# A change to a kernel

A Trainium2 kernel in raw Bass. Each change is traced through the code before it is run; then its result is given, and at the end why.

## The inputs

From the reference program:

~~~python
kernel_name = 'mk_seq_preln_d2_jaxref_r8_2e0dbc'
~~~

The reference program's inputs, by name, type and shape:

~~~text
L0_attn_x: float32 [4, 1024, 128]
L0_attn_Wq: float32 [128, 128]
L0_attn_bq: float32 [128]
L0_attn_Wk: float32 [128, 128]
L0_attn_bk: float32 [128]
L0_attn_Wv: float32 [128, 128]
L0_attn_bv: float32 [128]
L0_attn_Wo: float32 [128, 128]
L0_attn_bo: float32 [128]
L0_ffn_Wr: float32 [128, 8]
L0_ffn_br: float32 [8]
L0_ffn_W1: float32 [8, 128, 128]
L0_ffn_b1: float32 [8, 128]
L0_ffn_W2: float32 [8, 128, 128]
L0_ffn_b2: float32 [8, 128]
L1_attn_Wq: float32 [128, 128]
L1_attn_Wk: float32 [128, 128]
L1_ffn_weight: float32 [128, 128]
L1_ffn_disha: float32 [64, 128]
~~~

## The kernel

This version passes the check below. Parts that the changes do not touch are left out, as marked.

~~~python
from collections import deque
from contextlib import ExitStack
import numpy as np
import concourse.bass as bass
from concourse import mybir
F32 = mybir.dt.float32
BF16 = mybir.dt.bfloat16
U32 = mybir.dt.uint32
ALU = mybir.AluOpType
ACT = mybir.ActivationFunctionType
AX = mybir.AxisListType
P = 128
B, S, D = 4, 1024, 128
H, HD = 16, 8
E, CAP = 8, B * S // 8
TILES = B * S // P
CH = 4
CW = CH * P
# ... lines 19 to 22 left out
KB = S // P
QC = S // CW
# ... lines 25 to 28 left out
AROWS = NPROD * HD + BIASROWS
SROWS = AROWS + MAXROWS
FILL = -3.0e38
# ... lines 32 to 37 left out
def constants():
# ... lines 39 to 53 left out
    after = np.stack([np.where(k > r + 64 * a, FILL, 0.0) for a in range(2)], 1)
    ahead = np.stack([np.where(r + 64 * a > k, FILL, 0.0) for a in range(2)], 1)
    at = np.arange(P) % 32
# ... lines 57 to 60 left out
    return {
# ... lines 62 to 71 left out
        "c_rank": np.tile((E - np.arange(E)).astype(np.float32), (P, 1)),
    }
def attention_units():
    out = []
    for slot, c in enumerate(range(QC - 1, -1, -1)):
        last = CH * (c + 1)
        mixed = [kb for pair in zip(range(last // 2), range(last - 1, last // 2 - 1, -1)) for kb in pair]
# ... lines 79 to 92 left out
UNITS = attention_units()
NU = len(UNITS)
FIRST = [min(u for u in range(NU) if UNITS[u][0] == s) for s in range(QC)]
# ... lines 96 to 101 left out
RING = 3
NPROBS = 4
VGROUP = 1
# ... lines 105 to 110 left out
EARLY_TIME = {"moments": ("dve", 1500), "power": ("pool", 1750), "scales": ("pool", 1000), "normal": ("pool", 800),
# ... lines 112 to 121 left out
def plan():
# ... lines 123 to 130 left out
    head, turn, held = 0, 0, [0] * RING
    exps_done, probs_done, pv_end, o_end, cut_end, rows_end = {}, {}, {}, {}, {}, {}
    order, exps_end, turn_use = [], {}, {}
    while s_todo or a_todo or v_todo or t_todo:
        ways = []
        if s_todo:
            n, u, heads = s_todo[0]
            g, slot = n * NU + u, UNITS[u][0]
            if (n, slot) in rows_end and (g < NPROBS or g - NPROBS in pv_end):
# ... lines 140 to 150 left out
                ready = max([ring_free[i] for i in banks] + [rows_end[n, slot] if u in FIRST else 0])
# ... lines 152 to 156 left out
        if v_todo:
            n, u = v_todo[0]
            if (n, u + VGROUP - 1) in probs_done:
                ready = max(probs_done[n, u + i] for i in range(VGROUP))
                if u in FIRST:
                    ready = max(ready, o_end.get(n * QC + UNITS[u][0] - 1, 0))
# ... lines 163 to 199 left out
        elif kind == "V":
# ... lines 201 to 214 left out
            for name in EARLY_AT.get(tick, []) if 0 <= b < EARLY else []:
                order.append(("E", n, name, b, int(name in EARLY_AT.get(tick - 1, []))))
                engine, time = EARLY_TIME.get(name, (None, 0))
# ... lines 218 to 228 left out
            elif name:
                order.append(("E", n, name, 0, c))
                engine, time = EARLY_TIME[name]
# ... lines 232 to 245 left out
def build(nc, x, Wq, bq, Wk, bk, Wv, bv, Wo, bo, Wr, br, W1, b1, W2, b2, W1q, W1k, Wf, disha, consts, out):
    ctx = ExitStack()
    with ctx:
        def sb(name, shape, dt=F32):
            return ctx.enter_context(nc.sbuf_tensor(name, shape, dt))
        def sem(name):
            return ctx.enter_context(nc.semaphore(name))
        bank2 = [ctx.enter_context(nc.psum_tensor(f"bank2_{i}", [P, 2 * CW], F32)) for i in range(2)]
        ring = ctx.enter_context(nc.psum_tensor("ring", [P, RING * CW], F32))
# ... lines 255 to 265 left out
        ident = sb("ident", [P, P])
# ... lines 267 to 297 left out
        o_in = [sem(f"o_in{b}") for b in range(B)]
# ... lines 299 to 304 left out
        def load_later_weights(queue):
# ... lines 306 to 315 left out
            for dst, src in loads:
                queue.dma_start(dst, src).then_inc(wts_in, 16)
# ... lines 318 to 326 left out
        x_in = [sem(f"x_in{b}") for b in range(B)]
        xres_in, fill_in, slots_clear = sem("xres_in"), sem("fill_in"), sem("slots_clear")
        scale = 1.0 / float(np.sqrt(np.float32(HD)))
# ... lines 330 to 333 left out
        NBUF = H // GH
# ... lines 335 to 337 left out
        parts_out = [sem(f"parts_out{b}") for b in range(B)]
# ... lines 339 to 343 left out
        def load_operands(sp, n):
# ... lines 345 to 347 left out
            for h in range(2):
                rows = slice(64 * h, 64 * h + HD * NPROD)
                for c in range(QC):
                    sp.dma_start(q_op[rows, buf, c, :, :],
                                 q_dram[n, h, :, :, :, CW * c:CW * c + CW].rearrange("j p d s -> (p d) j s")).then_inc(op_in[buf], 16)
# ... lines 353 to 367 left out
        with att:
# ... lines 369 to 371 left out
            mv = asb("mv0", [P, B, KB, 2])
            ve = asb("ve0", [P, B, KB])
            rs = asb("rs0", [P, B, KB])
            nt = asb("nt0", [P, 2, KB])
# ... lines 376 to 394 left out
            def prepare_sync(sp):
# ... lines 396 to 401 left out
                for h in range(2):
                    sp.dma_start(q_op[64 * h + HD * NPROD:64 * h + AROWS, :, :, :, :].rearrange("r n c p f -> r (n c p f)"),
                                 consts["c_qrows"].bitcast(BF16)[h]).then_inc(const_in, 16)
                    sp.dma_start(k_op[64 * h + HD * NPROD:64 * h + SROWS, :, :, :].rearrange("r n p s -> r (n p) s"),
                                 consts["c_krows"].bitcast(BF16).unsqueeze(1)
                                 .to_broadcast([BIASROWS + MAXROWS, 2 * NBUF, S])).then_inc(const_in, 16)
# ... lines 408 to 429 left out
            def load_residuals(sp, s):
                if s == 0:
                    sp.wait_ge(parts_out[B - 1], 16 * NSTORE)
# ... lines 433 to 451 left out
            def prepare_vector(dve):
# ... lines 453 to 457 left out
                def moments(b):
                    dve.wait_ge(x_in[b], 16)
                    for i in range(KB):
                        last = nc.vector.bn_stats(stats[:, b, i, :], xn[:, KB * b + i, :])
                    link(last)
                    for i in range(KB):
                        last = nc.vector.bn_aggr(mv[:, b, i, :], stats[:, b, i, :])
                    link(last)
                    nc.vector.tensor_scalar_add(ve[:, b, :], mv[:, b, :, 1], EPS).then_inc(var_ready, 1)
                def scales(b):
# ... lines 468 to 472 left out
                    nc.vector.scalar_tensor_tensor(nm[:, b, :], mv[:, b, :, 0], -1.0, r,
                                                   ALU.mult, ALU.mult).then_inc(moments_ready, 1)
# ... lines 475 to 481 left out
                def cut(k):
# ... lines 483 to 492 left out
                    for i in range(CH):
                        t = CH * k + i
                        dst = v_all[:, 4 * (t // KB):4 * (t // KB) + 4, t % KB, :, 0:HD]
# ... lines 496 to 540 left out
            def prepare_scalar(act):
                act.dma_start(ident[:, :], consts["c_ident"]).then_inc(w_in, 16)
# ... lines 543 to 550 left out
                nc.scalar.mul(bsc[:, 0:1], bqc[:, :], scale).then_inc(bias_ready, 1)
# ... lines 552 to 558 left out
                def norm_rows(k):
                    b = k // 2
                    act.wait_ge(moments_ready, b + 1)
                    for u in range(CH * k, CH * k + CH):
                        last = nc.scalar.activation(xn[:, u, :], xn[:, u, :], ACT.Identity,
                                                    bias=nm[:, b, u % KB:u % KB + 1],
                                                    scale=rs[:, b, u % KB:u % KB + 1])
                    last.then_inc(xn_by_act, 1)
                take(0)
                for k in range(CHUNKS):
# ... lines 569 to 573 left out
                    for z, ps in enumerate((psQ, psK)):
# ... lines 575 to 580 left out
                        nc.scalar.activation(parts[k // 2][:, z, 0, to], ps[k % 2], ACT.Identity,
                                             bias=bsc[:, z:z + 1], scale=sc).then_inc(hi_ready, 1)
# ... lines 583 to 595 left out
            psS = ring[:, :].rearrange("p (k f) -> p k f", k=RING)
# ... lines 597 to 599 left out
            def _(sp):
                def rows_of_maxima(n, slot):
                    c = QC - 1 - slot
                    sp.wait_ge(ring_read, TURN[n, slot])
                    for h in range(2):
                        for m in range(MAXROWS):
                            r = (h * MAXROWS + m) * 2 * CH
                            dst = q_op[64 * h + AROWS + m:64 * h + AROWS + m + 1, n % NBUF, c, :, :]
# ... lines 608 to 612 left out
                def load_reciprocals(b):
# ... lines 614 to 619 left out
                    sp.dma_start(r["rdb"], rden_dram[b].unsqueeze(0).to_broadcast([HD, H, S])).then_inc(rdb_in, 16)
# ... lines 621 to 660 left out
            def _(pe):
# ... lines 662 to 690 left out
                def turn_maxima(n, slot, use):
                    bank, free, _ = use
                    if free:
                        pe.wait_ge(ring_read, free)
# ... lines 695 to 698 left out
                def scores(n, u, heads, use):
                    slot, c, kb, q0, w, diag = UNITS[u]
                    buf = n % NBUF
                    bank0, free, _ = use
                    if u in FIRST:
                        pe.wait_ge(m_in[slot], 16 * NMIN * (n + 1))
                    if free:
                        pe.wait_ge(ring_read, free)
# ... lines 707 to 734 left out
                for kind, n, *args in ORDER:
# ... lines 736 to 743 left out
                    elif kind == "E" and args[0] == "project":
# ... lines 745 to 747 left out
                        if free:
                            pe.wait_ge(ring_read, free)
# ... lines 750 to 783 left out
            def _(act):
                def exps(n, u, heads, use):
# ... lines 786 to 792 left out
                    dst = probs[:, u % NPROBS, h0:h0 + len(heads), pairs[0]:pairs[-1] + 1, 0:w]
                    nc.scalar.activation(dst, src, ACT.Exp).then_inc(ring_read, 1)
                def maxima_rows(n, slot, use):
# ... lines 796 to 799 left out
                    nc.scalar.copy(mrows[:, slot, :], psS[0:NROW, bank, :].bitcast(BF16)[:, 0:P]).then_inc(ring_read, 1)
# ... lines 801 to 807 left out
                for kind, n, *args in ORDER:
# ... lines 809 to 814 left out
                    elif kind == "E" and args[0] == "project":
                        _, b, c, (bank, _, turn) = args
                        act.wait_ge(ring_fill, turn)
                        nc.scalar.copy(r["st"][:, c, :], psS[:, bank, :]).then_inc(ring_read, 1)
            @block.gpsimd
            def _(pool):
                links = [0]
                def mask(n, u):
                    pool.wait_ge(ring_read, EXPS_END[n, u])
                    tri = probs[:, u % NPROBS, :, :, 0:P].rearrange("p h j q -> p (h j) q")
                    nc.gpsimd.affine_select(out=tri, in_=tri, compare_op=ALU.is_ge, fill=0.0, base=0,
                                            pattern=[[0, GH], [1, P]], channel_multiplier=-1).then_inc(masked, 1)
                def cut_maxima(n, slot):
# ... lines 828 to 831 left out
                    first = neg_max[:, n % 2, slot, 0, :, :, :].rearrange("p h j t -> p h (j t)")
                    hi, mid = mparts[:, slot, :, 0, :], mparts[:, slot, :, 1, :]
                    if slot == 0:
                        pool.wait_ge(low_ready, n + 1)
                        first = low_max[:, n % 2, :, :]
                    nc.gpsimd.tensor_copy(hi, first).then_inc(cut_chain, 1)
                    links[0] += 1
                    pool.wait_ge(cut_chain, links[0])
                    nc.gpsimd.tensor_tensor(mid, first, hi, ALU.subtract).then_inc(cut_ready, 1)
                def add_bias(b, c):
# ... lines 842 to 846 left out
                    nc.gpsimd.tensor_tensor(x1, x1, w["bob"][:, :].unsqueeze(1).to_broadcast([P, CH, D]),
                                            ALU.add).then_inc(xb_ready, 1)
                def divide(b, c):
# ... lines 850 to 852 left out
                    nc.gpsimd.tensor_tensor(ot[:, b, to], ot[:, b, to], r["rdb"][:, to], ALU.mult).then_inc(at_ready, 1)
                def add_projected(c, turn):
# ... lines 855 to 857 left out
                    nc.gpsimd.tensor_tensor(x1, x1, r["st"][:, c, :].rearrange("p (i d) -> p i d", i=CH), ALU.add).then_inc(x1_ready, 1)
# ... lines 859 to 872 left out
                for kind, n, *args in ORDER:
# ... lines 874 to 877 left out
                    elif kind == "E":
# ... lines 879 to 886 left out
                        elif name == "normal":
                            last = nc.gpsimd.tensor_scalar(r["xn2"][:, c, :], rows[:, c, X1:X1 + D], r["mv2"][:, c, 0:1],
                                                           r["nt2"][:, 1, c:c + 1], ALU.subtract, ALU.mult)
                            if c % CH == CH - 1:
                                last.then_inc(xn2_ready, 1)
                        elif name == "bias":
# ... lines 893 to 898 left out
        later_stages(nc, ctx, sb, sem, w, dict(
            rows=rows, ot=ot, den=den, ident=ident, half_pow=half_pow, banks=half + [b0, b1_, b2_, b3],
            wts_in=wts_in, o_in=o_in, xb_ready=xb_ready, rden_ready=rden_ready, n_later=NLATER,
            slots_clear=slots_clear, slots_dram=slots_dram, x1_dram=x1_dram, y_dram=y_dram, router=router, place_counts=place_counts,
# ... lines 903 to 911 stand in the diff
            followers[a].append(i)
    rank = {}
    def height(i):
# ... lines 915 to 933 stand in the diff
    items = {("reciprocal", 0): ("dve", 960, LANDED, []), ("fold", 0): ("dve", 900, 1500, [])}
    group = {k: g for g, ks in enumerate(GROUPS) for k in ks}
    K0 = QC * EARLY
    for k in range(CHUNKS):
        if k >= K0:
            items["rb", k] = ("pe", 1400, 0, [("reciprocal", 0)] + [("divide", k - 1)] * (k > K0))
            items["divide", k] = ("dve", 650, 0, [("rb", k)])
        items["project", k] = ("pe", 1350, 0, [("divide", k)] * (k >= K0) + [("add", k - 4)] * (k >= 4))
        items["add", k] = ("dve", 2300, 0, [("project", k)])
        items["apply", k] = ("act", 1700, 0, [("scales", group[k])])
        items["turned", k] = ("pe", 1250, 0, [("apply", k)] + [("take", k - 2)] * (k >= 2))
        items["columns", k] = ("act", 600, 0, [("turned", k)] + [("logits", k - 2)] * (k >= 2))
        items["logits", k] = ("pe", 1300, 0, [("columns", k)])
        items["take", k] = ("dve", 220, 0, [("logits", k)])
    for g, ks in enumerate(GROUPS):
        items["power", g] = ("pool", 250 + 780 * len(ks), 0, [("add", ks[-1])])
        items["scales", g] = ("dve", 800, 0, [("power", g)])
    for r in range(B):
        items["choose", r] = ("dve", 2000, 0, [("take", QC * r + QC - 1)])
        items["exps", r] = ("act", 280, 0, [("choose", r)])
        items["counts", r] = ("pe", 1200, 0, [("choose", r), ("fold", 0)] + [("place", r - 1)] * (r > 0))
        items["place", r] = ("dve", 2100, 0, [("counts", r), ("exps", r)])
# ... lines 956 to 962 left out
    for _, _, _, after in items.values():
# ... lines 964 to 966 left out
class Router:
# ... lines 968 to 973 left out
    def moments(self, dve, k):
        nc, r, rows = self.nc, self.r, self.rows
        for u in range(CH * k, CH * k + CH):
            last = nc.vector.bn_stats(r["stats2"][:, u, :], rows[:, u, X1:X1 + D])
        self.link(dve, last)
        for u in range(CH * k, CH * k + CH):
            last = nc.vector.bn_aggr(r["mv2"][:, u, :], r["stats2"][:, u, :])
        self.link(dve, last)
        c = slice(CH * k, CH * k + CH)
        nc.vector.tensor_scalar_add(r["ve2"][:, c], r["mv2"][:, c, 1], EPS).then_inc(self.sems["ve2_ready"], 1)
    def choose(self, dve, b):
# ... lines 985 to 992 left out
        self.link(dve, nc.vector.tensor_tensor(hot[:, c, :], hot[:, c, :], w["rank"][:, :].unsqueeze(1).to_broadcast([P, n, E]), ALU.mult))
# ... lines 994 to 996 left out
        if b < EARLY:
            by_expert = hot[:, c, :].rearrange("p u e -> p e u")
            if b == 0:
                self.link(dve, nc.vector.tensor_reduce(seen[:, 1, :], by_expert, AX.X, ALU.add))
            else:
                self.link(dve, nc.vector.tensor_reduce(more, by_expert, AX.X, ALU.add))
                self.link(dve, nc.vector.tensor_tensor(seen[:, b + 1, :], seen[:, b, :], more, ALU.add))
            self.link(dve, nc.vector.tensor_copy(seenb[:, b + 1, :], seen[:, b + 1, :]))
    def place(self, dve, b, counts):
# ... lines 1006 to 1009 left out
        nc.vector.tensor_reduce(col[:, 2, c], ex[:, c, :], AX.X, ALU.add)
        self.link(dve, nc.vector.tensor_tensor(pos[:, c, :], counts, hot[:, c, :], ALU.mult))
        nc.vector.reciprocal(col[:, 3, c], col[:, 2, c])
        self.link(dve, nc.vector.tensor_reduce(col[:, 4, c], pos[:, c, :], AX.X, ALU.add))
        self.link(dve, nc.vector.tensor_scalar(col[:, 5, c], col[:, 4, c], float(CAP), None, ALU.is_lt))
        nc.vector.tensor_tensor(gate[:, c], col[:, 5, c], col[:, 3, c], ALU.mult)
        self.link(dve, nc.vector.tensor_scalar(col[:, 1, c], col[:, 1, c], -float(CAP), float(CAP * E + NOWHERE), ALU.mult, ALU.add))
        self.link(dve, nc.vector.tensor_tensor(col[:, 4, c], col[:, 4, c], col[:, 1, c], ALU.add))
        self.link(dve, nc.vector.scalar_tensor_tensor(col[:, 4, c], col[:, 5, c], -float(NOWHERE), col[:, 4, c], ALU.mult, ALU.add))
        nc.vector.tensor_copy(self.rows[:, c, GATE], gate[:, c])
# ... lines 1020 to 1037 stand in the diff
        shared[k] for k in ("rows", "ot", "den", "ident", "half_pow", "banks", "slots_dram", "x1_dram", "y_dram"))
    wts_in, o_in, xb_ready, rden_ready, n_later, slots_clear = (
        shared[k] for k in ("wts_in", "o_in", "xb_ready", "rden_ready", "n_later", "slots_clear"))
    wo, wr, brb, rank, sel, incl, ones = (w[k] for k in ("wo", "wr", "brb", "rank", "sel", "incl", "ones"))
# ... lines 1042 to 1048 stand in the diff
    router, place_counts = shared["router"], shared["place_counts"]
    back = sb("back", [P, TILES], U32)
    es = rows[:, :, :].rearrange("p (e a) f -> p e a f", a=CH)
    xgt, hid = sb("xgt", [P, 2, CW]), sb("hid", [P, 2, CW])
    yb = sb("yb", [P, 2, CH, D])
    ye = sb("ye", [P, E, CH, D])
    x2 = xn2
    stats, mv = sb("stats1", [P, 2, TILES, 6]), sb("mv1", [P, 2, TILES, 2])
    ve, rs, nt = sb("ve1", [P, 2, TILES]), sb("rs1", [P, 2, TILES]), sb("nt1", [P, 2, 2, TILES])
    XE, DEEP = 4, 2
    xe = sb("xe", [P, XE, CH, D + 4])
# ... lines 1060 to 1066 stand in the diff
    t2_psum, xt2_ready, lg_psum, lg_taken, pos_psum, row_by_dve = (
        sem(n) for n in ("t2_psum", "xt2_ready", "lg_psum", "lg_taken", "pos_psum", "row_by_dve"))
    at_ready, x1_ready, x1_out, ve2_ready, pw2_ready, xn2_ready = (
# ... lines 1070 to 1072 left out
    es_in = [sem(f"es_in{e}") for e in range(E)]
    g_psum, xgt_ready, z_psum, hid_ready, y_psum, yb_ready, ye_ready, y_out = (
        sem(n) for n in ("g_psum", "xgt_ready", "z_psum", "hid_ready", "y_psum", "yb_ready", "ye_ready", "y_out"))
# ... lines 1076 to 1086 stand in the diff
    psProj, psRb, psT2 = banks[0:4], banks[6], banks[4:6]
    psFold = psPos = banks[7]
    psBack = banks[6]
# ... lines 1090 to 1092 left out
    def _(sp):
        for k in range(CHUNKS):
            sp.wait_ge(x1_ready, k + 1)
            sp.dma_start(x1_dram[CW * k:CW * k + CW, :].rearrange("(u p) d -> p u d", p=P),
                         rows[:, CH * k:CH * k + CH, X1:X1 + D]).then_inc(x1_out, 16)
        sp.wait_ge(x1_out, 16 * CHUNKS)
        for j in range(CHUNKS):
# ... lines 1100 to 1103 left out
            for q in range(B):
                src = x1_dram[S * q:S * q + S, :].rearrange("(u t) d -> t u d", t=32)
                sp.dma_start(x2[32 * q:32 * q + 32, CH * j:CH * j + CH, :], src[:, CH * j:CH * j + CH, :]).then_inc(x2_in[j], 16)
        sp.wait_ge(scattered, 16 * TILES)
# ... lines 1108 to 1113 left out
        for j in range(CHUNKS):
            sp.wait_ge(res_ready, j + 1)
            for q in range(B):
                dst = out[q].rearrange("(u t) d -> t u d", t=32)[:, CH * j:CH * j + CH, :]
                sp.dma_start(dst, res[32 * q:32 * q + 32, j % 2, :, :]).then_inc(res_out[j % 2], 16)
        for i in range(2):
            sp.wait_ge(res_out[i], 16 * B * CHUNKS // 2)
    @block.gpsimd
    def _(pool):
# ... lines 1123 to 1127 left out
        def send_rows(u):
            if u < TILES - CH:
                pool.wait_ge(row_ready, u + 1)
            else:
                pool.wait_ge(row_by_dve, u - (TILES - CH) + 1)
# ... lines 1133 to 1135 left out
        def fetch(j):
# ... lines 1137 to 1139 left out
            pool.wait_ge(x2_in[j], 16 * B)
            for u in range(CH * j, CH * j + CH):
                nc.gpsimd.indirect_dma_start(
                    out=x2[:, u, :], out_offset=None, in_=y_dram,
                    in_offset=bass.IndirectOffsetOnAxis(ap=back[:, u:u + 1], axis=0),
                    bounds_check=E * CAP - 1, oob_is_err=False).then_inc(y_in[j], 16)
        def root(z, j):
# ... lines 1147 to 1156 stand in the diff
                power(i)
            elif name == "send":
                send_rows(i)
        for name, j in LAST_ORDER:
            if name == "g":
# ... lines 1162 to 1169 stand in the diff
    def _(dve):
        chain = [0]
        def link(ins):
# ... lines 1173 to 1175 left out
        def divide(k):
            c = k - K0
            dve.wait_ge(rb_psum, c + 1)
            nc.vector.tensor_tensor(at[:, c, :], ot[:, EARLY, CW * c:CW * c + CW], psRb, ALU.mult).then_inc(at_ready, 1)
        def add(k):
# ... lines 1181 to 1184 left out
            nc.vector.tensor_tensor(x1, x1, psProj[k % 4].rearrange("p (i d) -> p i d", i=CH), ALU.add).then_inc(x1_ready, 1)
            dve.wait_ge(x1_ready, k + 1)
            router.moments(dve, k)
        def scales(g):
            c = slice(CH * GROUPS[g][0], CH * GROUPS[g][-1] + CH)
            dve.wait_ge(pw2_ready, g + 1)
            link(nc.vector.scalar_tensor_tensor(nt2[:, 0, c], ve2[:, c], -0.5, rs2[:, c], ALU.mult, ALU.mult))
            link(nc.vector.tensor_tensor(nt2[:, 1, c], nt2[:, 0, c], rs2[:, c], ALU.mult))
            link(nc.vector.scalar_tensor_tensor(rs2[:, c], nt2[:, 1, c], 1.5, rs2[:, c], ALU.add, ALU.mult))
            nc.vector.scalar_tensor_tensor(nt2[:, 2, c], mv2[:, c, 0], -1.0, rs2[:, c],
                                           ALU.mult, ALU.mult).then_inc(scales_ready, 1)
        def take_logits(k):
            dve.wait_ge(lg_psum, k + 1)
            nc.vector.tensor_tensor(lg[:, CH * k:CH * k + CH, :], psT2[k % 2][:, 0:CH * E].rearrange("p (u e) -> p u e", e=E),
                                    brb[:, :].unsqueeze(1).to_broadcast([P, CH, E]), ALU.add).then_inc(lg_taken, 1)
        dve.wait_ge(wts_in, 16 * n_later)
        for name, i in ROUTE_ORDER:
# ... lines 1202 to 1206 left out
            elif name == "add":
                add(i)
# ... lines 1209 to 1215 left out
            elif name == "place":
                dve.wait_ge(pos_psum, i + 1)
                router.place(dve, i, psPos[:, KB * E * i:KB * E * i + KB * E].rearrange("p (u e) -> p u e", e=E))
# ... lines 1219 to 1224 stand in the diff
                for u in range(TILES - CH, TILES):
                    nc.vector.tensor_scalar(rows[:, u, XG:XG + D], xn2[:, u, :], gate[:, u:u + 1], None,
# ... lines 1227 to 1232 stand in the diff
            nc.vector.tensor_tensor(yb[:, e % 2, :, :], psY[e % 2].rearrange("p (a d) -> p a d", a=CH),
                                    b2b[:, e:e + 1, :].to_broadcast([P, CH, D]), ALU.add).then_inc(yb_ready, 1)
            dve.wait_ge(yb_ready, e + 1)
            for a in range(CH):
                last = nc.vector.scalar_tensor_tensor(ye[:, e, a, :], yb[:, e % 2, a, :], es[:, e, a, GATE:GATE + 1],
                                                      es[:, e, a, X1:X1 + D], ALU.mult, ALU.add)
            last.then_inc(ye_ready, 1)
        def moments(z, j):
            c = range(CH * j, CH * j + CH)
            for u in c:
                last = nc.vector.bn_stats(stats[:, z, u, :], x2[:, u, :])
            link(last)
            for u in c:
                last = nc.vector.bn_aggr(mv[:, z, u, :], stats[:, z, u, :])
            link(last)
            t = slice(CH * j, CH * j + CH)
            nc.vector.tensor_scalar_add(ve[:, z, t], mv[:, z, t, 1], EPS).then_inc(ve_ready[z], 1)
        def scales_of(z, j):
            dve.wait_ge(root_ready[z], j + 1)
            c = slice(CH * j, CH * j + CH)
            v, r, t = ve[:, z, c], rs[:, z, c], nt[:, z, 0, c]
# ... lines 1254 to 1260 stand in the diff
                v = psMix[k].rearrange("p (i c) -> p i c", i=2)
                last = nc.vector.reciprocal(inv[:, CH * j + 2 * k:CH * j + 2 * k + 2], v[:, :, D])
            link(last)
            for i in range(CH):
                u = CH * j + i
                c0 = (i % 2) * (CW // 2)
# ... lines 1267 to 1280 stand in the diff
                moments(0, j)
            elif name == "n0":
# ... lines 1283 to 1290 stand in the diff
    def _(pe):
        pe.wait_ge(wts_in, 16 * n_later)
        def reciprocals(k):
            c = k - K0
            if k == K0:
                pe.wait_ge(rden_ready, B)
# ... lines 1297 to 1301 left out
        def project(k):
# ... lines 1303 to 1306 left out
            src = ot[:, k // QC, CW * (k % QC):CW * (k % QC) + CW] if k < K0 else at[:, k - K0, :]
# ... lines 1308 to 1323 left out
        nc.tensor.transpose(psFold[:, P:2 * P], wf[:, :], ident[:, :]).then_inc(fold_psum, 1)
# ... lines 1325 to 1337 left out
                else:
                    pe.wait_ge(slot_ready, i)
                place_counts(i, psPos[:, KB * E * i:KB * E * i + KB * E]).then_inc(pos_psum, 1)
# ... lines 1341 to 1350 stand in the diff
        pe.wait_ge(scattered, 16 * TILES)
        pe.wait_ge(lg_taken, CHUNKS)
        idle_work(psY[1], 6)
        def columns_of(e):
# ... lines 1355 to 1357 left out
            for a in range(CH):
                last = nc.tensor.transpose(psG[e % 2][:, P * a:P * a + P], es[:, e, a, XG:XG + D], ident[:, :])
# ... lines 1360 to 1374 left out
        for e in range(E + 1):
            if e + 1 < E:
                columns_of(e + 1)
            if e < E:
# ... lines 1379 to 1384 stand in the diff
                pe.wait_ge(xt3_ready, j)
            for i in range(CH):
                last = nc.tensor.transpose(psT3[:, P * i:P * i + P], xe[:, j % XE, i, 0:D], ident[:, :])
            last.then_inc(t3_psum, 1)
        def u_of(j):
# ... lines 1390 to 1392 left out
            nc.tensor.matmul(psU, aqk[:, :], xt3[:, j % DEEP, :], start=True, stop=True).then_inc(u_psum, 1)
        def scores(j):
# ... lines 1395 to 1397 left out
            for i in range(CH):
                last = nc.tensor.matmul(psS[:, P * i:P * i + P], xt3[:, j % DEEP, P * i:P * i + P],
                                        ut[:, j % DEEP, P * i:P * i + P], start=True, stop=True)
            last.then_inc(s_psum, 1)
        def mixed(j):
            pe.wait_ge(em_ready, j + 1)
            if j >= 1:
                pe.wait_ge(x3_ready, j)
            for i in range(CH):
                c0 = (i % 2) * (CW // 2)
                last = nc.tensor.matmul(psMix[i // 2][:, c0:c0 + D + 1], ee[:, j % DEEP, i, :], xe[:, j % XE, i, 0:D + 1],
# ... lines 1409 to 1426 stand in the diff
                t3(j)
            elif name == "u":
                u_of(j)
            elif name == "s":
                scores(j)
            elif name == "mixed":
                mixed(j)
            elif name == "t4":
                t4(j)
# ... lines 1436 to 1438 left out
    def _(act):
        def apply(k):
            act.wait_ge(scales_ready, [k in g for g in GROUPS].index(True))
            for u in range(CH * k, CH * k + CH):
                last = nc.scalar.activation(xn2[:, u, :], rows[:, u, X1:X1 + D], ACT.Identity, bias=nt2[:, 2, u:u + 1],
                                            scale=rs2[:, u:u + 1])
# ... lines 1445 to 1470 left out
        def hidden(e):
# ... lines 1472 to 1474 left out
            nc.scalar.activation(hid[:, e % 2, :], psZ[e % 2], ACT.Relu, bias=b1c[:, e:e + 1]).then_inc(hid_ready, 1)
        columns_of(0)
        for e in range(E):
# ... lines 1478 to 1497 stand in the diff
                    act.wait_ge(s_psum, j - DEEP + 1)
                nc.scalar.copy(xt3[:, j % DEEP, :], psT3).then_inc(xt3_ready, 1)
            elif name == "ut":
                act.wait_ge(u_psum, j + 1)
                if j >= DEEP:
                    act.wait_ge(s_psum, j - DEEP + 1)
                nc.scalar.copy(ut[:, j % DEEP, :], psU).then_inc(ut_ready, 1)
            elif name == "te":
                act.wait_ge(s_psum, j + 1)
                if j >= 1:
                    act.wait_ge(ee_ready, j)
                nc.scalar.activation(th[:, :, :].rearrange("p i t -> p (i t)"), psS, ACT.Tanh,
                                     scale=1.0 / float(np.sqrt(np.float32(D)))).then_inc(th_ready, 1)
                act.wait_ge(th_ready, j + 1)
# ... lines 1512 to 1519 stand in the diff
                    act.wait_ge(f_psum, j - DEEP + 1)
                nc.scalar.copy(xt4[:, j % DEEP, :], psT4).then_inc(xt4_ready, 1)
# ... lines 1522 to 1524 left out
def kernel(**inputs):
# ... lines 1526 to 1529 left out
    for name in _INS:
        a = np.ascontiguousarray(inputs[name])
        arrays[f"in_{name}"] = a
        args.append(nc.dram_tensor(f"in_{name}", a.shape, mybir.dt.from_np(a.dtype), kind="ExternalInput").ap())
    for name, a in constants().items():
        arrays[name] = a
        consts[name] = nc.dram_tensor(name, a.shape, mybir.dt.from_np(a.dtype), kind="ExternalInput").ap()
    result = nc.dram_tensor("out_0", (B, S, D), F32, kind="ExternalOutput").ap()
    build(nc, *args, consts, result)
    return _run(nc, [arrays], core_ids=[0]).results[0]["out_0"]
~~~

## The check

Each version is built for the chip and then run in the instruction-level simulator with its race detector on. The run must end, and the outputs must be finite and agree with the reference within bounds. A version can fail by a data race, a semaphore race, a deadlock, NaN or inf, wrong values, a read of memory that it has not written, or a refusal by the build. The simulator fills memory that was never written with NaN and refuses most reads of bytes that still belong to an earlier tile. The race detector takes semaphore waits and drains, with what follows from them, as order. Queue order serves between TensorE's matmuls and transposes, except in the row-tile case below; on another engine it does not order a compute instruction's write after an earlier compute instruction's read, whatever the distance. It also counts as data races, when nothing orders them, two engines on one PSUM bank and 32-partition quadrant, reads included; two matmuls from different row tiles of one tiling mode into one bank and quadrant; and two Pool instructions in which different Q7 cores both read or both write the same 16 partitions, the cores being counted from each operand's start partition. A wait on an engine's compute instruction covers its earlier compute instructions. Most reads of SBUF or PSUM bytes last written under another tensor's name are refused, padding included.

## Change 1, to the kernel above

~~~diff
--- before.py
+++ after.py
@@ -903,9 +903,10 @@
             at_ready=at_ready, x1_ready=x1_ready, x1_out=x1_out, ve2_ready=ve2_ready, pw2_ready=pw2_ready, xn2_ready=xn2_ready,
             lg_ready=lg_ready, ex_ready=ex_ready, hot_ready=hot_ready, slot_ready=slot_ready, row_ready=row_ready,
             scattered=scattered), r, out)
-def list_schedule(items, hop, soon):
+def list_schedule(items, hop, soon, trials=1):
     for i, (_, _, _, after) in items.items():
         after += [(i[0], i[1] - 1)] if (i[0], i[1] - 1) in items else []
+        after[:] = sorted(set(after))
     followers = {i: [] for i in items}
     for i, (_, _, _, after) in items.items():
         for a in after:
@@ -915,19 +916,36 @@
         if i not in rank:
             rank[i] = items[i][1] + max([height(f) + hop for f in followers[i]], default=0)
         return rank[i]
-    free = dict(dve=0.0, act=0.0, pe=0.0, pool=0.0)
-    done, order = {}, []
-    while len(order) < len(items):
-        ways = []
-        for i, (engine, time, at, after) in items.items():
-            if i not in done and all(a in done for a in after):
-                start = max([free[engine], at] + [done[a] + (hop if items[a][0] != engine else 0) for a in after])
-                ways.append((start, i))
-        first = min(ways)[0]
-        start, i = max((w for w in ways if w[0] <= first + soon), key=lambda w: height(w[1]))
-        free[items[i][0]] = done[i] = start + items[i][1]
-        order.append(i)
-    return order
+    for i in items:
+        height(i)
+    rng = np.random.default_rng(1)
+    best, best_order = None, None
+    for trial in range(trials):
+        key = {i: rank[i] + (6000 * rng.standard_normal() if trial else 0.0) for i in items}
+        free = dict(dve=0.0, act=0.0, pe=0.0, pool=0.0, lag=0.0)
+        missing = {i: len(items[i][3]) for i in items}
+        ready = {i: items[i][2] for i in items}
+        ways = [i for i in items if not missing[i]]
+        order, end = [], 0.0
+        while ways:
+            starts = {i: max(ready[i], free[items[i][0]]) for i in ways}
+            first = min(starts.values())
+            i = max((w for w in ways if starts[w] <= first + soon), key=key.get)
+            engine, time = items[i][:2]
+            done = starts[i] + time
+            if engine != "lag":
+                free[engine] = done
+            end = max(end, done)
+            order.append(i)
+            ways.remove(i)
+            for f in followers[i]:
+                missing[f] -= 1
+                ready[f] = max(ready[f], done + (hop if items[f][0] != engine else 0))
+                if not missing[f]:
+                    ways.append(f)
+        if best is None or end < best:
+            best, best_order = end, order
+    return best_order
 GROUPS = [(QC * b, QC * b + 1) for b in range(EARLY)] + [(k,) for k in range(QC * EARLY, CHUNKS)]
 def route_plan():
     LANDED = 10500
@@ -1020,18 +1038,21 @@
         nc.vector.tensor_copy(r["slot"][:, c], col[:, 4, c]).then_inc(sems["slot_ready"], 1)
 def last_plan():
     XE, DEEP = 4, 2
-    STAGES = [("g", "pool", 5200, None), ("m0", "dve", 1450, None), ("p0", "pool", 1050, None), ("n0", "dve", 750, None), ("a0", "act", 1700, ("mixed", XE)), ("t3", "pe", 900, ("x3", 1)),
-              ("x3", "act", 620, ("s", DEEP)), ("u", "pe", 1100, ("ut", 1)), ("ut", "act", 620, ("s", DEEP)), ("s", "pe", 1100, ("te", 1)),
-              ("te", "act", 1260, ("mixed", DEEP)), ("mask", "pool", 1300, None), ("mixed", "pe", 1100, ("mix", 1)),
-              ("mix", "dve", 3000, None), ("p1", "pool", 1050, None), ("n1", "dve", 750, None), ("a1", "act", 1700, ("t4", DEEP)), ("t4", "pe", 900, ("x4", 1)),
-              ("x4", "act", 620, ("f", DEEP)), ("f", "pe", 1100, ("add", 1)), ("add", "dve", 700, None)]
+    STAGES = [("g", "pool", 5200, [], None), ("landed", "lag", 1500, ["g"], None), ("m0", "dve", 1450, ["landed"], None),
+              ("p0", "pool", 1050, ["m0"], None), ("n0", "dve", 700, ["p0"], None), ("a0", "act", 1650, ["n0"], ("mixed", XE)),
+              ("t3", "pe", 900, ["a0"], ("x3", 1)), ("x3", "act", 600, ["t3"], ("s", DEEP)), ("u", "pe", 900, ["x3"], ("ut", 1)),
+              ("ut", "act", 600, ["u"], ("s", DEEP)), ("s", "pe", 1200, ["ut"], ("te", 1)), ("te", "act", 1260, ["s"], ("mixed", DEEP)),
+              ("mask", "dve", 690, ["te"], None), ("mixed", "pe", 1750, ["mask"], ("mix", 1)), ("mix", "dve", 1400, ["mixed"], None),
+              ("m1", "dve", 1500, ["mix"], None), ("p1", "pool", 1050, ["m1"], None), ("n1", "dve", 520, ["p1"], None),
+              ("t4", "pe", 900, ["mix"], ("x4", 1)), ("x4", "act", 600, ["t4"], ("f", DEEP)), ("f", "pe", 1200, ["x4"], ("add", 1)),
+              ("add", "dve", 1400, ["f", "n1"], None)]
     items = {}
     for j in range(CHUNKS):
-        for at, (name, engine, time, held) in enumerate(STAGES):
-            items[name, j] = (engine, time, 0, [(STAGES[at - 1][0], j)] * (at > 0))
+        for name, engine, time, after, held in STAGES:
+            items[name, j] = (engine, time, 0, [(a, j) for a in after])
             if held and j >= held[1]:
                 items[name, j][3].append((held[0], j - held[1]))
-    return list_schedule(items, 150, 150)
+    return list_schedule(items, 180, 150, 1500)
 LAST_ORDER = last_plan()
 def later_stages(nc, ctx, sb, sem, w, shared, r, out):
     rows, ot, den, ident, half_pow, banks, slots_dram, x1_dram, y_dram = (
@@ -1042,7 +1063,7 @@
     samet, w1, w2, b1c, b2b, w1q, w1k, wf, dis = (
         w[k] for k in ("samet", "w1", "w2", "b1c", "b2b", "w1q", "w1k", "wf", "dis"))
     aqk = sb("aqk", [P, D])
-    wft = sb("wft", [P, D])
+    wft, centre, wfc = sb("wft", [P, D]), sb("centre", [P, P]), sb("wfc", [P, D])
     at = sb("at", [P, 2, CW])
     xn2, xt2, mv2, ve2, rs2, nt2, lg, ex, gate, slot, pos = (
         r[k] for k in ("xn2", "xt2", "mv2", "ve2", "rs2", "nt2", "lg", "ex", "gate", "slot", "pos"))
@@ -1060,7 +1081,7 @@
     xt3, ut = sb("xt3", [P, DEEP, CW]), sb("ut", [P, DEEP, CW])
     th, ee = sb("th", [P, CH, P]), sb("ee", [P, DEEP, CH, P])
     inv = sb("inv", [P, TILES])
-    xn4, xt4 = sb("xn4", [P, DEEP, CH, D]), sb("xt4", [P, DEEP, CW])
+    xt4 = sb("xt4", [P, DEEP, CW])
     res = sb("res", [P, 2, CH, D])
     v_chain = sem("v_chain")
     rb_psum, proj_psum, scales_ready = (sem(n) for n in ("rb_psum", "proj_psum", "scales_ready"))
@@ -1076,11 +1097,11 @@
     x2_in, y_in = ([sem(f"{n}{j}") for j in range(CHUNKS)] for n in ("x2_in", "y_in"))
     back_psum, back_ready = sem("back_psum"), sem("back_ready")
     fold_psum, fold_ready = sem("fold_psum"), sem("fold_ready")
-    ve_ready, nt_ready = ([sem(f"{n}{i}") for i in range(2)] for n in ("ve_ready", "nt_ready"))
+    ve_ready, nt_ready = [sem(f"ve_ready{i}") for i in range(2)], sem("nt_ready")
     root_ready = [sem(f"root_ready{i}") for i in range(2)]
     xe_ready, t3_psum, xt3_ready, u_psum, ut_ready = (sem(n) for n in ("xe_ready", "t3_psum", "xt3_ready", "u_psum", "ut_ready"))
     s_psum, th_ready, ee_ready, em_ready, mix_psum, x3_ready = (sem(n) for n in ("s_psum", "th_ready", "ee_ready", "em_ready", "mix_psum", "x3_ready"))
-    xn4_ready, t4_psum, xt4_ready, f_psum, res_ready = (sem(n) for n in ("xn4_ready", "t4_psum", "xt4_ready", "f_psum", "res_ready"))
+    t4_psum, xt4_ready, f_psum, res_ready, wfc_ready = (sem(n) for n in ("t4_psum", "xt4_ready", "f_psum", "res_ready", "wfc_ready"))
     res_out = [sem(f"res_out{i}") for i in range(2)]
     psG, psZ, psY = banks[0:2], banks[2:4], banks[4:6]
     psT3, psU, psS, psMix, psT4, psOut = banks[0], banks[1], banks[2], banks[3:5], banks[5], banks[6]
@@ -1147,10 +1168,6 @@
             pool.wait_ge(ve_ready[z], j + 1)
             c = slice(CH * j, CH * j + CH)
             nc.gpsimd.tensor_tensor(rs[:, z, c], ve[:, z, c], half_pow[:, 0:CH], ALU.pow).then_inc(root_ready[z], 1)
-        def mask(j):
-            pool.wait_ge(ee_ready, j + 1)
-            nc.gpsimd.tensor_tensor(ee[:, j % DEEP], ee[:, j % DEEP], samet[:, :].unsqueeze(1).to_broadcast([P, CH, P]),
-                                    ALU.mult).then_inc(em_ready, 1)
         pool.wait_ge(slots_clear, 16 * E * CAP // (2 * P))
         for name, i in ROUTE_ORDER:
             if name == "power":
@@ -1162,8 +1179,6 @@
                 fetch(j)
             elif name == "p0":
                 root(0, j)
-            elif name == "mask":
-                mask(j)
             elif name == "p1":
                 root(1, j)
     @block.vector
@@ -1219,6 +1234,7 @@
             elif name == "fold":
                 dve.wait_ge(fold_psum, 1)
                 nc.vector.tensor_copy(aqk[:, :], psFold[:, 0:P])
+                nc.vector.tensor_scalar_add(centre[:, :], ident[:, :], -1.0 / D)
                 nc.vector.tensor_tensor(wft[:, :], psFold[:, P:2 * P], dis[:, :], ALU.add).then_inc(fold_ready, 1)
             elif name == "gated_last":
                 dve.wait_ge(slot_ready, B)
@@ -1227,6 +1243,7 @@
                                             ALU.mult).then_inc(row_by_dve, 1)
         dve.wait_ge(back_psum, 1)
         nc.vector.tensor_copy(back[:, :], psBack[:, 0:TILES]).then_inc(back_ready, 1)
+        nc.vector.tensor_copy(wfc[:, :], psBack[:, P:2 * P]).then_inc(wfc_ready, 1)
         nc.vector.memset(xe[:, :, :, D:D + 1], 1.0)
         for e in range(E):
             dve.wait_ge(y_psum, e + 1)
@@ -1254,7 +1271,12 @@
             link(nc.vector.scalar_tensor_tensor(t, v, -0.5, r, ALU.mult, ALU.mult))
             link(nc.vector.tensor_tensor(t, t, r, ALU.mult))
             link(nc.vector.scalar_tensor_tensor(t, t, 1.5, r, ALU.add, ALU.mult))
-            nc.vector.scalar_tensor_tensor(nt[:, z, 1, c], mv[:, z, c, 0], -1.0, t, ALU.mult, ALU.mult).then_inc(nt_ready[z], 1)
+            if z == 0:
+                nc.vector.scalar_tensor_tensor(nt[:, z, 1, c], mv[:, z, c, 0], -1.0, t, ALU.mult, ALU.mult).then_inc(nt_ready, 1)
+        def mask(j):
+            dve.wait_ge(ee_ready, j + 1)
+            nc.vector.tensor_tensor(ee[:, j % DEEP], ee[:, j % DEEP], samet[:, :].unsqueeze(1).to_broadcast([P, CH, P]),
+                                    ALU.mult).then_inc(em_ready, 1)
         def mix(j):
             dve.wait_ge(mix_psum, j + 1)
             for k in range(2):
@@ -1267,14 +1289,15 @@
                 last = nc.vector.scalar_tensor_tensor(x2[:, u, :], psMix[i // 2][:, c0:c0 + D], inv[:, u:u + 1],
                                                       x2[:, u, :], ALU.mult, ALU.add)
             last.then_inc(x3_ready, 1)
-            dve.wait_ge(x3_ready, j + 1)
-            moments(1, j)
         def add_out(j):
             dve.wait_ge(f_psum, j + 1)
             if j >= 2:
                 dve.wait_ge(res_out[j % 2], 16 * B * (j // 2))
-            nc.vector.tensor_tensor(res[:, j % 2, :, :], x2[:, CH * j:CH * j + CH, :],
-                                    psOut.rearrange("p (i d) -> p i d", i=CH), ALU.add).then_inc(res_ready, 1)
+            for i in range(CH):
+                u = CH * j + i
+                last = nc.vector.scalar_tensor_tensor(res[:, j % 2, i, :], psOut[:, P * i:P * i + P], nt[:, 1, 0, u:u + 1],
+                                                      x2[:, u, :], ALU.mult, ALU.add)
+            last.then_inc(res_ready, 1)
         for name, j in LAST_ORDER:
             if name == "m0":
                 dve.wait_ge(y_in[j], 16 * CH)
@@ -1283,8 +1306,13 @@
                 scales_of(0, j)
             elif name == "n1":
                 scales_of(1, j)
+            elif name == "mask":
+                mask(j)
             elif name == "mix":
                 mix(j)
+            elif name == "m1":
+                dve.wait_ge(x3_ready, j + 1)
+                moments(1, j)
             elif name == "add":
                 add_out(j)
     @block.tensor
@@ -1341,10 +1369,10 @@
         pe.wait_ge(slot_ready, B)
         for b in range(B):
             for q in range(B):
-                last = nc.tensor.matmul(psBack[32 * b:32 * b + 32, 0:TILES].rearrange("p (w q) -> p w q", q=B)[:, :, q],
+                nc.tensor.matmul(psBack[32 * b:32 * b + 32, 0:TILES].rearrange("p (w q) -> p w q", q=B)[:, :, q],
                                         ident[:, 32 * q:32 * q + 32], r["col"][:, 4, KB * b:KB * b + KB], start=True, stop=True,
                                         tile_position=(0, 32 * b))
-        last.then_inc(back_psum, 1)
+        nc.tensor.matmul(psBack[:, P:2 * P], centre[:, :], wft[:, :], start=True, stop=True).then_inc(back_psum, 1)
         def idle_work(bank, n):
             for _ in range(n):
                 nc.tensor.matmul(bank[:, CW // 2:], ident[:, :], sel[:, 0:2, :].rearrange("p c m -> p (c m)"), start=True, stop=True)
@@ -1379,6 +1407,9 @@
                 expert_in(e)
             if e >= 1:
                 expert_out(e - 1)
+        for n in range(1, CH + 1):
+            pe.wait_ge(y_in[0], 16 * n)
+            idle_work(psT4, 4)
         def t3(j):
             pe.wait_ge(xe_ready, j + 1)
             if j >= 1:
@@ -1409,18 +1440,20 @@
                                         start=True, stop=True)
             last.then_inc(mix_psum, 1)
         def t4(j):
-            pe.wait_ge(xn4_ready, j + 1)
+            pe.wait_ge(x3_ready, j + 1)
             if j >= 1:
                 pe.wait_ge(xt4_ready, j)
             for i in range(CH):
-                last = nc.tensor.transpose(psT4[:, P * i:P * i + P], xn4[:, j % DEEP, i, :], ident[:, :])
+                last = nc.tensor.transpose(psT4[:, P * i:P * i + P], x2[:, CH * j + i, :], ident[:, :])
             last.then_inc(t4_psum, 1)
         def f(j):
             pe.wait_ge(xt4_ready, j + 1)
-            if j >= 1:
+            if j == 0:
+                pe.wait_ge(wfc_ready, 1)
+            else:
                 pe.wait_ge(res_ready, j)
             for i in range(CH):
-                last = nc.tensor.matmul(psOut[:, P * i:P * i + P], xt4[:, j % DEEP, P * i:P * i + P], wft[:, :], start=True, stop=True)
+                last = nc.tensor.matmul(psOut[:, P * i:P * i + P], xt4[:, j % DEEP, P * i:P * i + P], wfc[:, :], start=True, stop=True)
             last.then_inc(f_psum, 1)
         for name, j in LAST_ORDER:
             if name == "t3":
@@ -1478,20 +1511,18 @@
             if e + 1 < E:
                 columns_of(e + 1)
             hidden(e)
-        def apply_of(z, j):
-            act.wait_ge(nt_ready[z], j + 1)
-            if z == 0 and j >= XE:
+        def apply_of(j):
+            act.wait_ge(nt_ready, j + 1)
+            if j >= XE:
                 act.wait_ge(mix_psum, j - XE + 1)
-            if z == 1 and j >= DEEP:
-                act.wait_ge(t4_psum, j - DEEP + 1)
             for i in range(CH):
                 u = CH * j + i
-                dst = xe[:, j % XE, i, 0:D] if z == 0 else xn4[:, j % DEEP, i, :]
-                last = nc.scalar.activation(dst, x2[:, u, :], ACT.Identity, bias=nt[:, z, 1, u:u + 1], scale=nt[:, z, 0, u:u + 1])
-            last.then_inc(xe_ready if z == 0 else xn4_ready, 1)
+                last = nc.scalar.activation(xe[:, j % XE, i, 0:D], x2[:, u, :], ACT.Identity, bias=nt[:, 0, 1, u:u + 1],
+                                            scale=nt[:, 0, 0, u:u + 1])
+            last.then_inc(xe_ready, 1)
         for name, j in LAST_ORDER:
             if name == "a0":
-                apply_of(0, j)
+                apply_of(j)
             elif name == "x3":
                 act.wait_ge(t3_psum, j + 1)
                 if j >= DEEP:
@@ -1512,8 +1543,6 @@
                 if j >= DEEP:
                     act.wait_ge(mix_psum, j - DEEP + 1)
                 nc.scalar.activation(ee[:, j % DEEP, :, :], th[:, :, :], ACT.Exp).then_inc(ee_ready, 1)
-            elif name == "a1":
-                apply_of(1, j)
             elif name == "x4":
                 act.wait_ge(t4_psum, j + 1)
                 if j >= DEEP:
~~~

### Trace

1. The diff, hunk by hunk.
- `list_schedule`: 1500 randomised trials for `LAST_ORDER`, duplicate dependencies removed, a "lag" pseudo-engine; `ROUTE_ORDER` uses one trial.
- `last_plan`: explicit dependencies; `mask` moves to DVE; new `m1`, `landed`; `a1` removed; `t4` follows `mix`; `add` follows `f` and `n1`.
- New SBUF `centre` [128,128], `wfc` [128,128]; `xn4` removed.
- `nt_ready` becomes one semaphore; `xn4_ready` goes; `wfc_ready` is new.
- Pool loses `mask`.
- DVE `fold` writes `centre`; DVE copies `psBack[:, 128:256]` into `wfc`.
- `scales_of` increments only for z = 0; DVE `mask`; `moments(1, j)` moves to `m1`; `add_out` becomes four `scalar_tensor_tensor`.
- PE: `back_psum` moves to a new matmul into `banks[6]`; new waits on `y_in[0]` with `idle_work(psT4, 4)` on `banks[5]`; `t4` reads `x2`; `f` reads `wfc`.
- ACT: `apply_of` keeps z = 0 only.

2. Sizes. TILES = 4·1024/128 = 32, CH = 4, CW = 512. `slice(CH*j, CH*j+CH)` over 32 tiles gives CHUNKS = 8. E = 8, B = 4.

3. `list_schedule`. `missing[i]` counts the deduplicated list, and `followers` is built after the `sorted(set(...))` line, so each dependency is decremented once. An item enters `ways` only when all its dependencies are in `order`, so the order is topological. `free["lag"]` exists. The name "landed" matches no branch in any printed engine loop. The end of the PE chain (lines 1436 to 1438) is left out.

4. `centre` and the new matmul. DVE writes `centre` from `ident`, then `wft` with `.then_inc(fold_ready, 1)`. A wait on that instruction covers the earlier one. Is the PE read ordered? PE runs `pe.wait_ge(slot_ready, B)` just before. `slot_ready` comes from the last DVE instruction of `place`; `("place", r)` follows `("counts", r)`, which follows `("fold", 0)`. So the DVE `fold` precedes every `place`, and that wait covers both writes. `ident` was read on PE before `fold_psum`, which DVE waits on, so its load is ordered too.

5. `banks[6]`. Sixteen column-tile matmuls write columns 0:32, then the new one writes 128:256 with `start=True`. The Trainium skill, "PSUM — Partial Sum Buffer", states that a first matmul clears the written-bits of the bank, not its data, so columns 0:32 survive. All use 128 contraction rows, hence no different row tiles. Matmuls complete in program order per the same page, so `back_psum` = 1 covers all seventeen. DVE reads both ranges after `dve.wait_ge(back_psum, 1)`. The next PE write to the bank is `f(0)` on `psOut`, behind `pe.wait_ge(wfc_ready, 1)`, raised by the later of the two copies. Bank ordered.

6. Arithmetic. `centre` = I − 1/128 is symmetric, so `wfc` = centre·`wft`. `x2·wfc` = (x2 − mean)·`wft`; times rstd `nt[:, 1, 0, u]` it equals the old normalised product. `res` = psOut·rstd + x2. Operands: one PSUM tensor input, one SBUF pointer scalar, one SBUF tensor, all from partition 0, fp32; the same form as in `mix`.

7. The new PE waits. `fetch(j)` issues, for u in 4j..4j+3, `indirect_dma_start(...).then_inc(y_in[j], 16)`. For j = 0 these are four gathers, u = 0, 1, 2, 3, with no wait between them in the printed loop, all on `y_in[0]`; the total is 64. The earlier consumer is `dve.wait_ge(y_in[j], 16 * CH)` = 64, the full count. The new loop:
- n = 1: `pe.wait_ge(y_in[0], 16)`
- n = 2: 32
- n = 3: 48
- n = 4: 64.
Which increments meet the wait for 16? The Trainium skill, "DMA: Bandwidth & Descriptors", states that each of 16 engines posts its own +1, that nothing orders DMAs across engines, and that two DMAs in flight on one semaphore can fill a partial count between them. So 16 can come from gather 0 alone, from gather 3 alone, or four engines of each; 32 and 48 are equally open. Only 64 names one set of increments. The waits guard no gathered data (`idle_work` reads `ident` and `sel`), but three of them are waits that different increments can meet. No line serialises the four gathers. This is a semaphore race on `y_in[0]`, present on every schedule.

8. `idle_work(psT4, 4)` writes `banks[5][:, 256:]`. `psY = banks[4:6]`, so this is `psY[1]`, and expert e = 7 uses 7 % 2 = 1. DVE reads it in `tensor_tensor(yb..., psY[e % 2], ...)` with `yb_ready`, then raises `ye_ready` = 8. Is the PE write after that read? The chain would be `ye_ready` → store to `y_dram` (`y_out`) → Pool `fetch` → `y_in[0]` → PE. The gather reads `y_dram`, so it has to follow all stores; the waits themselves are in lines 1108 to 1113 and 1137 to 1139, left out. Any increment on `y_in[0]` follows the issue of a gather, so physically the chain holds even at 16; whether the detector credits an ambiguous wait is open, and the wait of step 7 is executed before the matmul in any case.

9. `mask` on DVE. `dve.wait_ge(ee_ready, j+1)` orders it after ACT's Exp; PE `mixed` waits `em_ready` j+1. ACT rewrites `ee[:, j%2]` after `mix_psum` ≥ j−1, which follows `em_ready` ≥ j−1: j = 2 waits 1, j = 7 waits 6. `samet` load: DVE has `wts_in` waited at the start; the list of loads is left out. Pool's removed `ee_ready` wait guarded only `ee`.

10. `x2` after `mix`. `m1` waits `x3_ready` j+1; PE `t4` waits the same. `add_out` waits `f_psum` j+1, which follows `xt4_ready`, `t4_psum`, `x3_ready`, so its read of `x2` is ordered even without `m1`'s wait. `psT4` reuse keeps `xt4_ready` j. The removed `t4_psum` wait guarded `xn4` only.

11. `nt[:, 1, 0, u]`. Written by the third `link(...)` in `scales_of(1, j)`; `add` follows `n1` in the order. `link` is partly left out (lines 1173 to 1175); its use as increment-and-wait between dependent DVE operations orders the read. `nt_ready` counts 1..8 from z = 0 only, matching `act.wait_ge(nt_ready, j+1)`.

12. `res` and `psOut`. j = 2 waits `res_out[0]` 64, j = 7 waits `res_out[1]` 192, full counts so far. `res_ready` on the last of four covers all; `f(j)` waits `res_ready` j. Deadlock: each printed wait has a matching dependency (`mixed` held on `mix`, `f` on `add`, `t4` on `x4`); `y_in[0]` comes from `("g", 0)`, Pool's first item, which needs nothing from PE after the expert stage.

13. Weighing. The partial waits on `y_in[0]` at 16, 32 and 48 are certain on every schedule and come first, before the last stage begins. The `banks[5]` conflict of step 8 is only possible and follows the first such wait. Values and build look sound. The forecast is a semaphore race on `y_in[0]`.

Verdict before the run: it fails with a semaphore race (chance of passing: 12 in 100).

### Result

The version failed with a semaphore race.

~~~text
SemaphoreRace: PE (I-10232) waits for semaphore $209 y_in0 >= 16, which can be met by Pool (I-8989) (incremented it to 16) and also by Pool (I-8998) (incremented it to 64): on hardware the wait may pass after either.
~~~

## Trying a fix

Step 7 already found this fault. In the message, PE's I-10232 is its first wait, `y_in0 >= 16`; Pool's I-8989 brings $209 to 16 and I-8998 to 64, so both are gathers of `fetch(0)`. A repair needs one semaphore per paced gather, with DVE's wait following them.

~~~diff
--- before.py
+++ after.py
@@ -1096,4 +1096,5 @@
         sem(n) for n in ("g_psum", "xgt_ready", "z_psum", "hid_ready", "y_psum", "yb_ready", "ye_ready", "y_out"))
     x2_in, y_in = ([sem(f"{n}{j}") for j in range(CHUNKS)] for n in ("x2_in", "y_in"))
+    y0_in = [y_in[0]] + [sem(f"y0_in{i}") for i in range(1, CH)]
     back_psum, back_ready = sem("back_psum"), sem("back_ready")
     fold_psum, fold_ready = sem("fold_psum"), sem("fold_ready")
@@ -1164,5 +1165,5 @@
                     out=x2[:, u, :], out_offset=None, in_=y_dram,
                     in_offset=bass.IndirectOffsetOnAxis(ap=back[:, u:u + 1], axis=0),
-                    bounds_check=E * CAP - 1, oob_is_err=False).then_inc(y_in[j], 16)
+                    bounds_check=E * CAP - 1, oob_is_err=False).then_inc(y_in[j] if j else y0_in[u], 16)
         def root(z, j):
             pool.wait_ge(ve_ready[z], j + 1)
@@ -1301,5 +1302,6 @@
         for name, j in LAST_ORDER:
             if name == "m0":
-                dve.wait_ge(y_in[j], 16 * CH)
+                for landed in [y_in[j]] if j else y0_in:
+                    dve.wait_ge(landed, 16 * CH if j else 16)
                 moments(0, j)
             elif name == "n0":
@@ -1408,6 +1410,6 @@
             if e >= 1:
                 expert_out(e - 1)
-        for n in range(1, CH + 1):
-            pe.wait_ge(y_in[0], 16 * n)
+        for landed in y0_in:
+            pe.wait_ge(landed, 16)
             idle_work(psT4, 4)
         def t3(j):
~~~

Each of the four gathers of `fetch(0)` now raises its own semaphore to 16, the full count, so every PE wait has one possible source. DVE waits for all four before `moments(0, 0)`; later chunks still wait for 64. Three more semaphores must fit, and a left-out wait on `y_in[0]` for 64 would deadlock; both seem unlikely. The order on `banks[5]` from step 8 likely holds through the store waits before the gathers. Passing is likely. Chance of passing: 83 in 100.

The patched version passed the check.

The pass confirms the cause and, in the simulator only, since the patched version was not run on a chip, that three more semaphores fit and no left-out line needs 64 on `y_in[0]`, both of which the forecast guessed. The patch cures the fault and keeps all four filler bursts. One semaphore per gather is not the only repair: a Pool wait for each gather before the next is issued would also make the counts unambiguous, and so would a single PE wait for 64, which gives up the step-by-step pacing. It gives up three semaphores; the bursts follow the gathers in fixed order, so one that lands early releases none. No other printed place needs mending.

## Why change 1 failed

The rule comes from the Trainium skill, "DMA: Bandwidth & Descriptors": engines post their increments independently, so with several DMAs in flight on one semaphore a partial count does not say which landed. Before the change, the printed wait on this semaphore was the full count, `dve.wait_ge(y_in[j], 16 * CH)`.

The partial waits guard no gathered data, so on a chip they likely only pace the filler, provided the gathers follow the stores of `ye` in lines not printed.

The trace in hindsight. Step 7 decided it, and steps 8, 9 and 11 rested on left-out lines, step 3 in part; step 2 inferred CHUNKS = 8 from the slices.

The patched version keeps the filler on `psT4`, so its pass settles the `banks[5]` doubt of step 8 for the simulator, with the PE waits now unambiguous. It also keeps the code of steps 4 to 6 and 8 to 12 except for the waits on `y_in[0]`, which settles those doubts, including `link` and the `samet` load, to the same extent.

To carry over. When a change adds a wait on a semaphore that several in-flight DMAs increment, add up the increments and check whether the waited value is the full total. A partial value is safe if each increment that the wait does not count is ordered after the wait, or after the increments that it does count. Where neither holds, as for these four gathers, the check reports a race even when the wait only paces filler matmuls. If the pacing is wanted, one way is to give each DMA its own semaphore and let the consumer wait for all of them.
